# A change to a kernel

A Trainium2 kernel in raw Bass. Each change is traced through the code before it is run; then its result is given, and at the end why.

## The inputs

From the reference program:

~~~python
kernel_name = 'mk_adaln_d2_jaxref_r8_f3b044'
~~~

The reference program's inputs, by name, type and shape:

~~~text
L0_attn_x: float32 [32, 256, 128]
L0_attn_W_qkv: float32 [384, 128]
L0_attn_b_qkv: float32 [384]
L0_attn_W_out: float32 [128, 128]
L0_attn_b_out: float32 [128]
L0_ffn_Wr: float32 [128, 8]
L0_ffn_W1: float32 [8, 128, 512]
L0_ffn_W2: float32 [8, 512, 128]
L0_c: float32 [32, 128]
L0_wmod: float32 [128, 768]
L1_attn_ln_scale: float32 [128]
L1_attn_ln_bias: float32 [128]
L1_attn_wq: float32 [128, 128]
L1_attn_wk: float32 [128, 128]
L1_attn_wv: float32 [128, 128]
L1_ffn_rms_w: float32 [128]
L1_ffn_gate_w: float32 [8, 128]
L1_ffn_W1: float32 [8, 128, 512]
L1_ffn_b1: float32 [8, 512]
L1_ffn_W2: float32 [8, 512, 128]
L1_ffn_b2: float32 [8, 128]
L1_c: float32 [32, 128]
L1_wmod: float32 [128, 768]
~~~

## The kernel

This version passes the check below. Parts that the changes do not touch are left out, as marked.

~~~python
from contextlib import ExitStack
import concourse.bass as bass
from concourse import mybir
F32 = mybir.dt.float32
BF16 = mybir.dt.bfloat16
I32 = mybir.dt.int32
ACT = mybir.ActivationFunctionType
ALU = mybir.AluOpType
AX = mybir.AxisListType
P = 128
B, S, D = 32, 256, 128
NT = S // P
GROUP = 2
GT = GROUP * NT
HELD = 4
H, HD = 16, 8
HH = H // 2
E, F = 8, 512
# ... lines 19 to 25 left out
W = D + 4
BASE, GATE, WX = W, W + D, W + 2 * D
# ... lines 28 to 36 left out
NB = S // BLOCK
BROW = 64
SA, CA, GA, SB, CB, GB = range(6)
# ... lines 40 to 44 left out
EXP_SCALE = {0: (1.0, 2.0 ** -0.5), 1: (1.0, 1.0)}
# ... lines 46 to 50 left out
        self.handle, self.per = handle, per
    def after(self, b, n=None):
        return 2 * self.per + b * self.per + (self.per if n is None else n)
# ... lines 54 to 58 left out
    def start(self, eng):
        for h in self.handles:
            for x in h if isinstance(h, list) else [h]:
                eng.sem_inc(x, self.step * self.begun)
    def of(self, k):
        return self.step * (k + 1 + self.begun)
class Chain:
    def __init__(self, eng, handle):
        self.eng, self.handle, self.base, self.n = eng, handle, 0, 0
# ... lines 68 to 71 left out
    def mark(self, ins):
        ins.then_inc(self.handle, 1)
        self.n += 1
    def settle(self):
        if self.meanwhile:
            work, self.meanwhile = self.meanwhile, None
            work()
        self.eng.wait_ge(self.handle, self.base + self.n)
# ... lines 80 to 92 left out
def build(nc, a, out):
    with ExitStack() as ctx:
        def sb(name, shape, dt=F32):
            return ctx.enter_context(nc.sbuf_tensor(name, shape, dt))
# ... lines 97 to 117 left out
        token_ids = sb("token_ids", [P, B, NT])
# ... lines 119 to 123 left out
        qs_bias = sb("qs_bias", [P, 1])
# ... lines 125 to 138 left out
        X = [sb(f"X{u}", [P, NT, D]) for u in range(2)]
        XR = [sb(f"XR{u}", [P, NT, D]) for u in range(2)]
        X1 = [sb(f"X1{u}", [P, NT, D]) for u in range(2)]
        st = sb("st", [P, NT, 6])
        mv = [sb(f"mv{u}", [P, NT, 2]) for u in range(2)]
        rs = [sb(f"rs{u}", [P, NT]) for u in range(2)]
        xn = [sb(f"xn{u}", [P, NT, D]) for u in range(2)]
# ... lines 146 to 152 left out
        mneg = sb("mneg", [P, 2, NT, 2, HH], BF16)
        mrow = [sb(f"mrow{u}", [2 * HH, S], BF16) for u in range(2)]
        probs = [sb(f"probs{n}", [P, 2, NT, S]) for n in range(4)]
        heads = [sb(f"heads{n}", [P, S]) for n in range(2)]
        rsum = sb("rsum", [P, NT, HH])
        On = [sb(f"On{u}", [P, NT, H, HD]) for u in range(2)]
        OnT = sb("OnT", [P, S])
        yT = sb("yT", [P, S])
# ... lines 161 to 166 stand in the diff
        xb = [sb(f"xb{u}", [P, NT, D]) for u in range(2)]
        gb_row = [sb(f"gb_row{u}", [P, 1, D]) for u in range(2)]
        ga_rows = [sb(f"ga_rows{u}", [P, 2 * D]) for u in range(2)]
        wv_ga = [sb(f"wv_ga{u}", [P, 2 * D]) for u in range(2)]
        h2 = sb("h2", [P, HELD, NT, W])
        h3 = sb("h3", [P, HELD, NT, WX])
        h2T = sb("h2T", [P, S])
        eps_col = sb("eps_col", [P, 2])
        lg = sb("lg", [P, GT, E])
        rt = sb("rt", [P, 8, GT, E])
        r1 = sb("r1", [P, 16, GT])
        sel = sb("sel", [P, GT + 1, E], BF16)
        slot_in = [sb(f"slot_in{u}", [P, 2, GT], I32) for u in range(2)]
        run = sb("run", [P, E])
# ... lines 181 to 201 left out
        Bp = [ctx.enter_context(nc.psum_tensor(f"B{n}", [P, 2, NT, S], F32)) for n in range(2)]
        M0 = ctx.enter_context(nc.psum_tensor("M0", [P, 512], F32))
# ... lines 204 to 207 left out
        loads = [
# ... lines 209 to 213 left out
            (token_ids[:, :, :], a["token_ids"]),
# ... lines 215 to 219 left out
        stack_rows = [(stack[u][first:first + n, :, :, :], a[rows].bitcast(BF16))
                      for u in range(2) for rows, first, n in (("block_rows", BROW, 2 * NB), ("max_rows", MROW, 2))]
# ... lines 222 to 226 left out
        with nc.Block() as block:
            @block.sync
            def _(sp):
                for dst, src in loads:
                    sp.dma_start(dst, src).then_inc(loaded, 16)
                sp.wait_ge(stack_zero, 2)
                for dst, src in stack_rows:
                    sp.dma_start(dst, src).then_inc(stack_loaded, 16)
# ... lines 235 to 246 left out
            def _(act):
                act.wait_ge(loaded, 16 * len(loads))
                act.activation(silu[:, :, :], cT[:, :, :], ACT.Exp, scale=-1.0).then_inc(set_act, 1)
# ... lines 250 to 264 left out
            def _(dve):
# ... lines 266 to 272 left out
                for u in range(2):
                    ch.mark(dve.memset(slots_of(vals[u])[:, :, :, :, HD], 1.0))
                ch.mark(dve.memset(ones_row[:, :], 1.0))
                ch.mark(dve.memset(eps_col[:, 0:1], EPS))
                ch.mark(dve.memset(eps_col[:, 1:2], EPS_IN))
                ch.mark(dve.memset(ones_col[:, :, :], 1.0))
                ch.mark(dve.memset(h3[:, :, :, :], 0.0))
                ch.mark(dve.memset(sel[:, :, :], 0.0))
                dve.wait_ge(loaded, 16 * len(loads))
                ch.mark(dve.tensor_copy(run[:, :], region_row[:, :]))
                ch.mark(dve.tensor_tensor(wq[:, :, :], wq[:, :, :], scale_row[:, :, :], ALU.mult))
                ch.mark(dve.tensor_tensor(qs_bias[:, :], qk_bias[:, 0:1], q_scale[:, 0:1], ALU.mult))
# ... lines 285 to 287 left out
                dve.tensor_tensor(silu[:, :, :], silu[:, :, :], cT[:, :, :], ALU.mult).then_inc(ready, 1)
                for l in range(2):
# ... lines 290 to 294 left out
                    ch.mark(dve.tensor_copy(m[:, :, :].rearrange("p j b -> p (j b)"), M0[:, 0:6 * B]))
                    ch.mark(dve.tensor_copy(mod_sb[:, 0:512], am))
# ... lines 297 to 302 left out
                    for j in (GA, GB):
                        for g, t in ((m[:, j, :], qk[:, 0, 0:B]), (mod_sb[:, j * D:(j + 1) * D], qk[0:B, 1, 0:D])):
                            ch.link(dve.tensor_scalar(t, g, 0.0, 2.0, ALU.is_ge, ALU.mult))
                            ch.link(dve.tensor_scalar(t, t, -1.0, None, ALU.add))
                            ch.link(dve.scalar_tensor_tensor(out=g, in0=g, scalar=-1.0, in1=g, op0=ALU.mult, op1=ALU.max))
                            dve.scalar_tensor_tensor(out=g, in0=g, scalar=0.25, in1=t, op0=ALU.max, op1=ALU.mult)\
# ... lines 309 to 312 left out
                ch.link(dve.tensor_scalar(gob[:, :], modT[0][:, GA, :], out_bias[:, 0:1], None, ALU.mult))
        for layer in range(2):
            with nc.cleanup_on_exit():
                attention(nc, layer, locals())
            with nc.cleanup_on_exit():
                experts(nc, layer, locals())
LEAD, LAG = 3, 5
BUFFER = (0, 1, 1, 1, 0, 1, 0, 1)
HOLD = 4
def run_ticks(tick):
    for i in range(-LEAD, B + LAG):
        tick(lambda off, n=2: (i + off, (i + off) // n, (i + off) % n) if 0 <= i + off < B else None)
def held(at, off):
    return (*at(off), *at(off, HELD)[1:])
def group_done(at, off):
# ... lines 328 to 336 stand in the diff
        "wq wk wv wo qk_bias q_scale modT gob gate_w ln_cols".split())
    before_tri, ones_b, rev_iota, mod_rows, gathered, x_view, region_row = (g[n] for n in
        "before_tri ones_b rev_iota mod_rows gathered x_view region_row".split())
    gate_rows, ga_rows, wv_ga, wv_id = (g[n] for n in "gate_rows ga_rows wv_ga wv_id".split())
    gb_row, ones_col, Y, expert_out, XR, a, w1, w2, b1, b2 = (g[n] for n in
        "gb_row ones_col Y expert_out XR a w1 w2 b1 b2".split())
    n_choice = CHOICES[l]
    mod = modT[l]
# ... lines 345 to 348 left out
    def signals(*names, per=1):
        return [signal(n, per) for n in names]
# ... lines 351 to 359 left out
    stack_in = Transfers([[sem(f"stack_in{u}{h}") for h in range(2)] for u in range(2)], len(PRODUCTS))
    m_in = Transfers([[sem(f"m_in{u}{h}") for h in range(2)] for u in range(2)], 1)
    x1_out = transfers("x1_out", 1)
    gate_in = transfers("gate_in", 1, n=HELD)
    scat_out = transfers("rows_out", NT * n_choice, 0, n=HELD)
    def scattered_before(eng, q, v):
        if not (isinstance(q, int) and q == 0):
            eng.wait_ge(scat_out[v], scat_out.of(q - 1))
# ... lines 368 to 374 stand in the diff
    mT_read, b_exp, o_read = signal("mT_read", 2), signal("b_exp", HH), signal("o_read", 2)
    xn_T, qk_proj, v_proj, on_T, y_proj, y_T, h2_T, logits, pos = signals(
        "xn_T", "qk_proj", "v_proj", "on_T", "y_proj", "y_T", "h2_T", "logits", "pos")
    a_scores, m_T, b_scores, pv, o_T = (signal("a_scores", H), signal("m_T", 2), signal("b_scores", HH),
                                        signal("pv", 4), signal("o_T", 2))
    h2_ready, = signals("h2_ready")
    qk_high, qk_rem, qk_mid, split = signals("qk_high", "qk_rem", "qk_mid", "split")
    if l == 1:
        h3_ready = signal("h3_ready", 1)
        x2_ready, h_rows, base_ready, h_stats, h_rsqrt, rms_stats, rms_rsqrt, wv_ready = signals(
            "x2_ready", "h_rows", "base_ready", "h_stats", "h_rsqrt", "rms_stats", "rms_rsqrt", "wv_ready")
    dve_order, act_order, pool_order = sem("dve_order"), sem("act_order"), sem("pool_order")
    def start(eng, *sigs):
        for s in sigs:
            eng.sem_inc(s.handle, 2 * s.per)
    with nc.Block() as block:
        @block.sync
        def _(sp):
            def rows_of(view, b):
                return view[bass.ds(b, 1)].rearrange("o p t d -> (o p) t d")
            def mod_of(layer, b, first, n):
                return mod_rows[layer][bass.ds(b, 1), first * D:(first + n) * D]\
                    .rearrange("o (j d) -> o j d", j=n).broadcast_to([P, n, D])
            def load_front(b, k, u):
                if l == 0:
                    sp.wait_ge(xn_ready.handle, xn_ready.after(b - 2))
                    sp.dma_start(X[u][:, :, :], rows_of(x_view[0], b)).then_inc(x_in[u], 16)
                else:
                    sp.wait_ge(h_rows.handle, h_rows.after(b - 2))
                    sp.wait_ge(x2_out[u], x2_out.of(k - 1))
                    sp.dma_start(X[u][:, :, :], rows_of(x_view[1], b)).then_inc(x_in[u], 16)
                    for c in range(2):
                        sp.dma_start(Y[u][:, c, :, :], rows_of(y_view[c], b)).then_inc(front_in[u], 16)
                    sp.dma_start(front_rows[u][:, 0:2, :], mod_of(1, b, SA, 2)).then_inc(front_in[u], 16)
                    sp.dma_start(gb_row[u][:, :, :], mod_of(0, b, GB, 1)).then_inc(front_in[u], 16)
            def load_back(b, k, u):
                sp.wait_ge(h2_ready.handle, h2_ready.after(b - 2))
                if l == 0:
                    sp.dma_start(XR[u][:, :, :], rows_of(x_view[0], b)).then_inc(back_in[u], 16)
                sp.dma_start(back_rows[u][:, 1:3, :], mod_of(l, b, SB, 2)).then_inc(back_in[u], 16)
            def store_x2(b, k, u):
                sp.wait_ge(x2_ready.handle, x2_ready.after(b))
                sp.dma_start(rows_of(x_view[2], b), X[u][:, :, :]).then_inc(x2_out[u], 16)
            def load_x2(b, k, u):
                sp.wait_ge(base_ready.handle, base_ready.after(b - 2))
# ... lines 420 to 424 left out
            def stack_up(b, k, u, half):
                if half == 0:
                    sp.wait_ge(split.handle, split.after(b))
# ... lines 428 to 433 left out
            def stack_max(b, k, u, half):
                sp.wait_ge(mT_read.handle, mT_read.after(b, half + 1))
                sp.dma_start(stack[u][MROW:MROW + 2, HH * half:HH * half + HH, 0, :], mrow[half][:, :])\
                    .then_inc(m_in[u][half], 16)
            def load_gate(b, k, u, q, v):
                scattered_before(sp, q, v)
                sp.dma_start(h3[:, v, :, GATE:WX], mod_rows[1][bass.ds(b, 1), GB * D:(GB + 1) * D]
                             .rearrange("o (j d) -> o j d", j=1).broadcast_to([P, NT, D])).then_inc(gate_in[v], 16)
            def store_x1(b, k, u):
                sp.wait_ge(x1_ready.handle, x1_ready.after(b))
                sp.dma_start(rows_of(x_view[1 + 2 * l], b), X1[u][:, :, :]).then_inc(x1_out[u], 16)
# ... lines 445 to 451 left out
            def tick(at):
# ... lines 453 to 465 left out
                if at(-2):
                    if l:
                        load_gate(*held(at, -2))
# ... lines 469 to 476 left out
            for dst, src in weights:
                sp.dma_start(dst, src).then_inc(weights_in, 16)
# ... lines 479 to 483 left out
        def _(pool):
            start(pool, split, h2_ready, *([wv_ready, x2_ready] if l else []))
            ch = Chain(pool, pool_order)
            def low_part(b, k, u):
                pool.wait_ge(qk_mid.handle, qk_mid.after(b))
                pool.tensor_tensor(parts[u][:, :, 2, :], rem[:, :, :], parts[u][:, :, 1, :], ALU.subtract)\
                    .then_inc(split.handle, 1)
            def add_experts(b, k, u):
# ... lines 492 to 495 left out
                ch.link(pool.tensor_tensor(y[:, 0, :, :], y[:, 0, :, :], gb_row[u][:, :, :].broadcast_to([P, NT, D]), ALU.mult))
                pool.tensor_tensor(X[u][:, :, :], X[u][:, :, :], y[:, 0, :, :], ALU.add).then_inc(x2_ready.handle, 1)
            def gate_values(b, k, u):
                pool.wait_ge(ga_in[u], ga_in.of(k))
                pool.wait_ge(v_proj.handle, v_proj.after(b - 2))
                pool.tensor_tensor(wv_ga[u][:, :], wv_id[:, :], ga_rows[u][:, :], ALU.mult).then_inc(wv_ready.handle, 1)
            def modulate(b, k, u, q, v):
                pool.wait_ge(xn2_ready.handle, xn2_ready.after(b))
                pool.wait_ge(back_in[u], back_in.of(k))
                scattered_before(pool, q, v)
                ch.link(pool.tensor_tensor(h2[:, v, :, 0:D], xn2[:, :, :],
                                           back_rows[u][:, CB - GA:CB - GA + 1, :].broadcast_to([P, NT, D]), ALU.mult))
                pool.tensor_tensor(h2[:, v, :, 0:D], h2[:, v, :, 0:D],
                                   back_rows[u][:, SB - GA:SB - GA + 1, :].broadcast_to([P, NT, D]), ALU.add)\
                    .then_inc(h2_ready.handle, 1)
            def scatter(b, k, u, q, v):
                pool.wait_ge(slots_ready.handle, slots_ready.after(k))
# ... lines 513 to 515 left out
                for c in range(n_choice):
                    for t in range(NT):
                        place = slot_in[v // GROUP][:, c, u * NT + t:u * NT + t + 1]
                        pool.indirect_dma_start(gathered[l], bass.IndirectOffsetOnAxis(ap=place, axis=0),
                                                (h3 if l else h2)[:, v, t, :], None).then_inc(scat_out[v], 16)
            def tick(at):
# ... lines 522 to 525 left out
                if at(-2):
                    modulate(*held(at, -2))
                if at(-5):
                    scatter(*held(at, -5))
                if l and at(3):
                    add_experts(*at(3))
            run_ticks(tick)
            for v in range(HELD):
# ... lines 534 to 542 stand in the diff
                act.wait_ge(ready.handle, ready.after(b))
                ch.link(act.activation(dst, var, ACT.Ln, bias=eps))
                act.activation(dst, dst, ACT.Exp, scale=-0.5).then_inc(sig.handle, 1)
            def first_rsqrt(b, k, u):
                rsqrt_of(b, mv[u][:, :, 1], rs[u][:, :], stats, rsqrt)
            def inner_rsqrt(b, k, u):
                rsqrt_of(b, mv[u][:, :, 1], rs[u][:, :], h_stats, h_rsqrt, eps_col[:, 1:2])
            def second_rsqrt(b, k, u):
# ... lines 551 to 556 stand in the diff
                act.activation(hT[u][:, :], M0[:, 0:S], ACT.Identity,
                               bias=ln_cols[:, 1:2] if l else mod[:, SA, bass.ds(b, 1)],
                               scale=ln_cols[:, 0:1] if l else mod[:, CA, bass.ds(b, 1)]).then_inc(h_ready.handle, 1)
            def high_part(b, k, u):
                act.wait_ge(qk_proj.handle, qk_proj.after(b))
                for half in range(2):
                    act.wait_ge(stack_in[u][half], stack_in.of(k - 1))
                src, dst = Bp[0][:, 0, :, :], parts[u][:, :, 0, :]
                if l:
                    ins = act.activation(dst, src, ACT.Copy)
                else:
                    ch.mark(act.activation(dst[:, 0, :], src[:, 0, :], ACT.Identity, bias=qs_bias[:, 0:1]))
                    ins = act.activation(dst[:, 1, :], src[:, 1, :], ACT.Identity, bias=qk_bias[:, 1:2])
                ins.then_inc(qk_high.handle, 1)
            def mid_part(b, k, u):
                act.wait_ge(qk_rem.handle, qk_rem.after(b))
                act.activation(parts[u][:, :, 1, :], rem[:, :, :], ACT.Copy).then_inc(qk_mid.handle, 1)
            def values(b, k, u):
# ... lines 575 to 578 left out
                act.activation(slots_of(vals[u])[:, :, :, :, 0:HD], v.rearrange("p t (q h d) -> p t q h d", q=2, h=HH),
                               ACT.Copy).then_inc(v_ready.handle, 1)
            def max_rows(b, k, u, half):
                act.wait_ge(m_T.handle, m_T.after(b, half + 1))
                act.wait_ge(m_in[1 - u][half], m_in.of(k - 1 + u))
                act.activation(mrow[half][:, :], M0b[0:2 * HH, 2 * S:3 * S], ACT.Copy).then_inc(mT_read.handle, 1)
            def exps(b, k, u, c):
# ... lines 586 to 588 left out
                act.activation(probs[c % 4][:, :, :, :], Bp[BUFFER[c]][:, :, :, :], ACT.Exp,
                               scale=EXP_SCALE[l][c // 4]).then_inc(b_exp.handle, 1)
            def head_sums(b, k, u, s):
                act.wait_ge(pv.handle, pv.after(b, 2 * s + 2))
                act.wait_ge(o_T.handle, o_T.after(b - 1, s + 1))
                act.activation(heads[s][:, :], M1[:, 0:S], ACT.Copy).then_inc(o_read.handle, 1)
            def read_on(b, k, u):
                act.wait_ge(on_T.handle, on_T.after(b))
                act.activation(OnT[:, :], M0[:, 0:S], ACT.Copy).then_inc(onT_read.handle, 1)
            def read_y(b, k, u):
                act.wait_ge(y_proj.handle, y_proj.after(b))
                act.activation(yT[:, :], M0[:, S:2 * S], ACT.Identity, bias=gob[:, bass.ds(b, 1)],
                               scale=mod[:, GA, bass.ds(b, 1)]).then_inc(y_read.handle, 1)
            def second_h(b, k, u):
                act.wait_ge(h2_T.handle, h2_T.after(b))
                if l:
                    act.activation(h2T[:, :], M0[:, 0:S], ACT.Identity, scale=ln_cols[:, 2:3]).then_inc(h2T_read.handle, 1)
                else:
                    act.activation(h2T[:, :], M0[:, 0:S], ACT.Copy).then_inc(h2T_read.handle, 1)
            def weights(b, k, u):
                act.wait_ge(w_den.handle, w_den.after(k))
                if l:
                    act.activation(rt[:, 4, :, :], rt[:, 3, :, :], ACT.Exp).then_inc(w_exp.handle, 1)
                else:
                    act.activation(r1[:, 5, :], r1[:, 4, :], ACT.Exp).then_inc(w_exp.handle, 1)
            def tick(at):
# ... lines 615 to 617 left out
                def layer(n, step, off):
                    if l == n and at(off):
                        step(*at(off))
                def step(f, off, *args):
                    if at(off):
                        f(*at(off), *args)
                chunk(0)
                step(head_sums, -2, 1)
                step(second_h, -3)
                layer(0, first_rsqrt, 2)
# ... lines 628 to 641 stand in the diff
                if group_done(at, -4):
# ... lines 643 to 660 stand in the diff
            def aggregate(st, mv, sig=None):
                ch.settle_apart()
                for t in range(NT):
                    ins = dve.bn_aggr(mv[:, t, :], st[:, t, :])
                    if t < NT - 1 or sig is None:
                        ch.mark(ins)
                ch.settle()
                if sig is not None:
                    ins.then_inc(sig.handle, 1)
            def moments(x, st, mv, sig):
                for t in range(NT):
                    ch.mark(dve.bn_stats(st[:, t, :], x[:, t, :]))
                aggregate(st, mv, sig)
            def normed(x, mv, rs, dst, sig):
                for t in range(NT):
                    ins = dve.tensor_scalar(dst[:, t, :], x[:, t, :], mv[:, t, 0:1], rs[:, t:t + 1],
                                            ALU.subtract, ALU.mult)
                    if t < NT - 1:
                        ch.mark(ins)
                ins.then_inc(sig.handle, 1)
                ch.settle()
# ... lines 682 to 698 stand in the diff
                                          front_rows[u][:, CA:CA + 1, :].broadcast_to([P, NT, D]), ALU.mult))
                ch.link(dve.tensor_tensor(xn[u][:, :, :], xn[u][:, :, :],
                                          front_rows[u][:, SA:SA + 1, :].broadcast_to([P, NT, D]), ALU.add))
            def inner_stats(b, k, u):
                moments(xn[u], st, mv[u], h_stats)
            def inner_norm(b, k, u):
                dve.wait_ge(h_rsqrt.handle, h_rsqrt.after(b))
                normed(xn[u], mv[u], rs[u], xn[u], xn_ready)
            def remainder(b, k, u):
                dve.wait_ge(qk_high.handle, qk_high.after(b))
                dve.wait_ge(split.handle, split.after(b - 1))
                src, high = Bp[0][:, 0, :, :], parts[u][:, :, 0, :]
                if l:
                    ins = dve.tensor_tensor(rem[:, :, :], src, high, ALU.subtract)
                else:
                    ch.mark(dve.scalar_tensor_tensor(out=rem[:, 0, :], in0=src[:, 0, :], scalar=qs_bias[:, 0:1],
                                                     in1=high[:, 0, :], op0=ALU.add, op1=ALU.subtract))
                    ins = dve.scalar_tensor_tensor(out=rem[:, 1, :], in0=src[:, 1, :], scalar=qk_bias[:, 1:2],
                                                   in1=high[:, 1, :], op0=ALU.add, op1=ALU.subtract)
                ins.then_inc(qk_rem.handle, 1)
            def row_max(b, k, u, h):
# ... lines 720 to 722 left out
                dve.tensor_reduce(mx[u][:, h, :], A[h % 2][:, :, :], AX.X, ALU.max).then_inc(a_max.handle, 1)
            def split_max(b, k, u, half):
# ... lines 725 to 727 left out
                ch.link(dve.tensor_scalar(mneg[:, half, :, 0, :], v, -1.0, None, ALU.mult))
                dve.scalar_tensor_tensor(out=mneg[:, half, :, 1, :], in0=v, scalar=-1.0, in1=mneg[:, half, :, 0, :],
                                         op0=ALU.mult, op1=ALU.subtract).then_inc(m_split.handle, 1)
            def normalise(b, k, u, s):
                dve.wait_ge(o_T.handle, o_T.after(b, s + 1))
                if s == 0:
                    if l:
                        dve.wait_ge(x1_ready.handle, x1_ready.after(b - 2))
# ... lines 736 to 740 left out
                dve.tensor_tensor(On[u][:, :, HH * s:HH * s + HH, :], o[:, :, :, 0:HD],
                                  rsum[:, :, :].unsqueeze(3).broadcast_to([P, NT, HH, HD]), ALU.mult)\
                    .then_inc(o_norm.handle, 1)
            def x1_of(u, v):
                return h3[:, v, :, BASE:BASE + D] if l else X1[u][:, :, :]
            def gated_base(b, k, u):
                dve.wait_ge(x2_in[u], x2_in.of(k))
                dve.wait_ge(v_ready.handle, v_ready.after(b))
                dve.wait_ge(x1_ready.handle, x1_ready.after(b - 2))
                dve.tensor_tensor(xb[u][:, :, :], XR[u][:, :, :],
                                  M0[:, :].rearrange("p (t n) -> p t n", t=NT)[:, :, D:2 * D], ALU.add)\
                    .then_inc(base_ready.handle, 1)
            def residual(b, k, u, q, v):
                if l:
                    scattered_before(dve, q, v)
                    dve.wait_ge(base_ready.handle, base_ready.after(b))
                    dve.wait_ge(o_norm.handle, o_norm.after(b))
                    dve.tensor_tensor(x1_of(u, v), On[u][:, :, :, :].rearrange("p t h d -> p t (h d)"), xb[u][:, :, :],
                                      ALU.add).then_inc(x1_ready.handle, 1)
                else:
                    dve.wait_ge(back_in[u], back_in.of(k))
                    dve.wait_ge(x1_out[u], x1_out.of(k - 1))
                    dve.wait_ge(y_T.handle, y_T.after(b))
                    dve.tensor_tensor(X1[u][:, :, :], XR[u][:, :, :], M0[:, 0:S].rearrange("p (t d) -> p t d", t=NT),
                                      ALU.add).then_inc(x1_ready.handle, 1)
# ... lines 766 to 775 stand in the diff
                    ch.mark(dve.bn_stats(st2[:, t, :], h2[:, v, t, 0:D]))
# ... lines 777 to 788 stand in the diff
                ch.link(dve.tensor_tensor(cand, eq, rev_iota[:, :, :], ALU.mult))
                ch.link(dve.tensor_reduce(idx, cand, AX.X, ALU.max))
                ch.link(dve.tensor_tensor(dst, rev_iota[:, :, :], idx.unsqueeze(2).broadcast_to([P, GT, E]),
                                          ALU.is_equal))
            def read_logits(b, k, u):
                dve.wait_ge(logits.handle, logits.after(b))
                dve.tensor_copy(lg[:, u * NT:u * NT + NT, :], M0[:, LG:LG + NT * E].rearrange("p (t e) -> p t e", t=NT))\
                    .then_inc(logits_read.handle, 1)
            def group_rows(v):
                return (h3 if l else h2)[:, v - (GROUP - 1):v + 1, :, :].rearrange("p v t w -> p (v t) w")
            def choose_first(b, k, u, q, v):
                row = group_rows(v)
                ch.mark(dve.tensor_scalar(row[:, :, TOKEN], token_ids[:, bass.ds(b - (GROUP - 1), GROUP), :]
                                          .rearrange("p o t -> p (o t)"), 1.0, None, ALU.mult))
                dve.wait_ge(logits_read.handle, logits_read.after(b))
                first_of(lg[:, :, :], r1[:, 0, :], rt[:, 0, :, :], rt[:, 1, :, :], row[:, :, REV], rt[:, 2, :, :])
                if l:
                    dve.wait_ge(pos.handle, pos.after(k - 1))
                    dve.tensor_copy(sel[:, 0:GT, :], rt[:, 2, :, :]).then_inc(sel_ready.handle, 1)
                    dve.tensor_tensor(rt[:, 3, :, :], lg[:, :, :], r1[:, 0, :].unsqueeze(2).broadcast_to([P, GT, E]),
                                      ALU.subtract).then_inc(w_den.handle, 1)
            def choose_second(b, k, u, q, v):
                ch.link(dve.scalar_tensor_tensor(out=rt[:, 3, :, :], in0=rt[:, 2, :, :], scalar=-BIG, in1=lg[:, :, :],
                                                 op0=ALU.mult, op1=ALU.add))
                first_of(rt[:, 3, :, :], r1[:, 2, :], rt[:, 0, :, :], rt[:, 1, :, :], r1[:, 3, :], rt[:, 4, :, :])
                dve.wait_ge(pos.handle, pos.after(k - 1))
                dve.tensor_tensor(sel[:, 0:GT, :], rt[:, 2, :, :], rt[:, 4, :, :], ALU.add).then_inc(sel_ready.handle, 1)
                dve.tensor_tensor(r1[:, 4, :], r1[:, 2, :], r1[:, 0, :], ALU.subtract).then_inc(w_den.handle, 1)
            def weigh_choices(b, k, u, q, v):
                row = group_rows(v)
                dve.wait_ge(w_exp.handle, w_exp.after(k))
                if l:
                    ch.link(dve.tensor_reduce(r1[:, 6, :], rt[:, 4, :, :], AX.X, ALU.add))
                    ch.mark(dve.reciprocal(row[:, :, W0], r1[:, 6, :]))
                else:
                    ch.link(dve.tensor_scalar(r1[:, 6, :], r1[:, 5, :], 1.0, None, ALU.add))
                    ch.link(dve.reciprocal(row[:, :, W0], r1[:, 6, :]))
                    ch.mark(dve.tensor_tensor(row[:, :, W1], r1[:, 5, :], row[:, :, W0], ALU.mult))
            def place(b, k, u, q, v):
                dve.wait_ge(pos.handle, pos.after(k))
                ch.settle()
                ch.link(dve.tensor_tensor(rt[:, 5, :, :], M0[:, PS:PS + GT * E].rearrange("p (t e) -> p t e", t=GT),
                                          run[:, :].unsqueeze(1).broadcast_to([P, GT, E]), ALU.add))
                dve.tensor_tensor(run[:, :], run[:, :], M0[:, PS + GT * E:PS + GT * E + E], ALU.add)\
                    .then_inc(pos_read.handle, 1)
                for c in range(n_choice):
                    ch.link(dve.tensor_tensor(rt[:, 6 + c, :, :], rt[:, 2 + 2 * c, :, :], rt[:, 5, :, :], ALU.mult))
                for c in range(n_choice):
                    ch.mark(dve.tensor_reduce(r1[:, 8 + c, :], rt[:, 6 + c, :, :], AX.X, ALU.add))
                ch.settle()
                dve.wait_ge(pos_read.handle, pos_read.after(k))
                dve.tensor_copy(slot_in[v // GROUP][:, 0:n_choice, :], r1[:, 8:8 + n_choice, :]).then_inc(slots_ready.handle, 1)
            def tick(at):
# ... lines 842 to 850 left out
                def layer(n, step, off):
                    if l == n and at(off):
                        step(*at(off))
# ... lines 854 to 856 left out
                def rows(n, step, off):
                    if l == n and at(off):
                        step(*held(at, off))
                def group(n, step, off):
                    if l == n and group_done(at, off):
                        step(*held(at, off))
                step(split_max, -1, 1)
                maxima(0, 1)
# ... lines 865 to 871 stand in the diff
                maxima(5, 1)
                step(read_logits, -3)
                rows(1, residual, -2)
                maxima(6, 1)
# ... lines 876 to 888 stand in the diff
                rows(0, residual, -2)
# ... lines 890 to 907 stand in the diff
            start(pe, xn_T, qk_proj, v_proj, on_T, y_proj, y_T, h2_T, logits, pos, a_scores, m_T, b_scores, pv, o_T)
            def turn(tiles, ready, b, sig):
                pe.wait_ge(ready.handle, ready.after(b))
                for t in range(NT):
                    ins = pe.transpose(M0[:, t * P:(t + 1) * P], tiles[t], ident[:, :])
                ins.then_inc(sig.handle, 1)
            def by_tile(x):
                return [x[:, t, 0:D] for t in range(NT)]
            def turn_h2(b, k, u, q, v):
                turn(by_tile((h3 if l else h2)[:, v, :, :]), h3_ready if l else h2_ready, b, h2_T)
            def project_qk(b, k, u):
                pe.wait_ge(h_ready.handle, h_ready.after(b))
                pe.wait_ge(qk_rem.handle, qk_rem.after(b - 1))
                pe.wait_ge(b_exp.handle, b_exp.after(b - 2, 1))
# ... lines 922 to 945 left out
            def scores_b(b, k, u, c, hold):
                if c % 4 == 0:
                    pe.wait_ge(m_in[u][c // 4], m_in.of(k))
                if c == HOLD:
                    if hold is None:
                        pe.wait_ge(b_exp.handle, b_exp.after(b, 1))
                    else:
                        pe.wait_ge(qk_rem.handle, qk_rem.after(hold))
                else:
                    last = [d for d in range(c) if BUFFER[d] == BUFFER[c]]
                    pe.wait_ge(b_exp.handle, b_exp.after(b, last[-1] + 1) if last else b_exp.after(b - 1, HH + c - 1))
# ... lines 957 to 965 left out
            def weigh(b, k, u, g):
                s, q = g // 2, g % 2
                if g == 0:
                    pe.wait_ge(v_ready.handle, v_ready.after(b))
                pe.wait_ge(b_exp.handle, b_exp.after(b, 2 * g + 2))
# ... lines 971 to 979 left out
            def turn_heads(b, k, u, s):
                pe.wait_ge(o_read.handle, o_read.after(b, s + 1))
# ... lines 982 to 984 left out
            def project_out(b, k, u):
                pe.wait_ge(onT_read.handle, onT_read.after(b))
                pe.matmul(M0[:, S:2 * S], wo[:, :], OnT[:, :], start=True, stop=True).then_inc(y_proj.handle, 1)
            def gate(b, k, u):
                pe.wait_ge(h2T_read.handle, h2T_read.after(b))
                for t in range(NT):
                    ins = pe.matmul(M0[:, LG + t * E:LG + (t + 1) * E], h2T[:, t * P:(t + 1) * P], gate_w[:, l, :],
                                    start=True, stop=True)
                ins.then_inc(logits.handle, 1)
            def count(b, k, u):
                pe.wait_ge(sel_ready.handle, sel_ready.after(k))
                pe.matmul(M0[:, PS:PS + (GT + 1) * E], before_tri[:, :], sel[:, :, :].rearrange("p t e -> p (t e)"),
                          start=True, stop=False)
                for n in range(1, GT + 1):
                    ins = pe.matmul(M0[:, PS + n * E:PS + (GT + 1) * E], ones_b[:, :],
                                    sel[:, 0:GT + 1 - n, :].rearrange("p t e -> p (t e)"), start=False, stop=(n == GT))
# ... lines 1001 to 1003 left out
            def tick(at):
# ... lines 1005 to 1008 left out
                def m0_read(*uses):
                    for sig, off, *n in uses:
                        if at(off):
                            pe.wait_ge(sig.handle, sig.after(at(off)[0], *n))
# ... lines 1013 to 1015 left out
                        scores_b(*at(-1), c, at(1)[0] if at(1) else None)
                def heads_step(step, off, g):
                    if at(off):
                        step(*at(off), g)
                a_pass(0, 1)
                chunk(0)
                a_pass(2)
                heads_step(weigh, -2, 3)
                if at(-3):
                    m0_read((h_ready, 1), (mT_read, -1, 1), (mT_read, -2, 2))
                    turn_h2(*held(at, -3))
                a_pass(3)
                chunk(1)
                if at(1):
                    project_qk(*at(1))
                a_pass(4)
                heads_step(turn_heads, -2, 1)
                a_pass(5)
                if at(-3):
                    gate(*at(-3))
                chunk(2)
                a_pass(6)
                if at(-1):
                    m0_read((logits_read, -3), (h_ready, 1), (mT_read, -1, 1))
# ... lines 1040 to 1043 left out
                if at(0):
                    m0_read((mT_read, -1, 2), (h_ready, 1))
                    project_v(*at(0))
                a_pass(8)
                if at(-2) and l == 0:
                    m0_read((v_ready, 0), (mT_read, -1, 2), (logits_read, -3))
# ... lines 1050 to 1056 left out
                if at(-2) and l == 0:
                    turn([yT[:, t * P:(t + 1) * P] for t in range(NT)], y_read, at(-2)[0], y_T)
# ... lines 1059 to 1062 left out
                if group_done(at, -4):
                    m0_read(*[(x1_ready, -2)] * (l == 0), (base_ready if l else v_ready, 0), (logits_read, -3))
# ... lines 1065 to 1070 left out
                if at(0):
                    if group_done(at, -4):
                        pe.wait_ge(pos_read.handle, pos_read.after(at(-4)[1]))
                    else:
                        m0_read(*[(x1_ready, -2)] * (l == 0), (base_ready if l else v_ready, 0))
                    turn_max(*at(0), 0)
                chunk(7)
                if at(2):
                    m0_read((mT_read, 0, 1), (h_ready, 1))
                    turn(by_tile(xn[at(2)[2]]), xn_ready, at(2)[0], xn_T)
            run_ticks(tick)
def experts(nc, l, g):
    extra = [g["probs"][u][:, :, 0, :] for u in range(2)]
    (ident, a, region_row, tile_iota, run, run_i, cnt_i, n_tiles, tile_base, reached, tile_tab,
     tile_e, tile_row, tile_rev, first_choice, row_weight, row_dest, w1, w2, b1, b2, w1s, w2s, row_end, xt, xtT, hid, yt, A, Bp,
     M0, M1, ln_cols, gathered, expert_out) = (g[n] for n in (
        "ident a region_row tile_iota run run_i cnt_i n_tiles tile_base reached tile_tab "
        "tile_e tile_row tile_rev first_choice row_weight row_dest w1 w2 b1 b2 w1s w2s row_end xt xtT hid yt A Bp "
        "M0 M1 ln_cols gathered expert_out").split())
# ... lines 1090 to 1093 left out
    def signals(*names):
        return [Signal(sem(n), 1) for n in names]
# ... lines 1096 to 1108 left out
    with nc.Block() as block:
# ... lines 1110 to 1164 left out
        def _(dve):
# ... lines 1166 to 1168 left out
            dve.tensor_copy(run_i[:, :], run[:, :]).then_inc(run_ready, 1)
# ... lines 1170 to 1198 left out
            def stage_w2(s, k, u, e):
                dve.wait_ge(second.handle, second.after(s - 2))
                dve.tensor_scalar(w2s[u][:, :, :], w2[:, bass.ds(e, 1), :, :].rearrange("p o f d -> p (o f) d"),
                                  1.0, None, ALU.mult).then_inc(w2_staged.handle, 1)
# ... lines 1203 to 1210 left out
            def route(s, k, u):
# ... lines 1212 to 1214 left out
                if l == 0:
# ... lines 1216 to 1222 left out
                    dve.scalar_tensor_tensor(out=row_dest[s % HELD][:, :], in0=is_first[:, 1, :], scalar=float(B * S),
                                             in1=x[:, :, TOKEN - D], op0=ALU.mult, op1=ALU.add).then_inc(routed.handle, 1)
                else:
                    ch.mark(dve.tensor_scalar(w[:, 0, :], x[:, :, W0 - D], 1.0, None, ALU.mult))
                    scattered_before(dve, s)
                    dve.tensor_scalar(row_dest[s % HELD][:, :], x[:, :, TOKEN - D], 1.0, None, ALU.mult).then_inc(routed.handle, 1)
            def read_y(s, k, u):
# ... lines 1230 to 1236 left out
                if l:
# ... lines 1238 to 1244 left out
                    ins = dve.tensor_tensor(y[:, :, :], y[:, :, :], extra[u][:, :, 0:D], ALU.add)
# ... lines 1246 to 1273 left out
        def _(act):
# ... lines 1275 to 1279 left out
            def activate(s, k, u):
# ... lines 1281 to 1285 left out
                else:
                    e = act.value_load(tile_e[0:1, bass.ds(s, 1)], min_val=0, max_val=E - 1)
                    for f in range(FC):
                        ins = act.activation(hid[u][:, f, :], src[:, f, :], ACT.Silu,
                                             bias=b1[:, bass.ds(e, 1), f:f + 1].rearrange("p o f -> p (o f)"))
# ... lines 1291 to 1305 left out
        def _(pe):
# ... lines 1307 to 1315 left out
            def to_hidden(s, k, u):
# ... lines 1317 to 1319 left out
                dst = Bp[u][:, :, :, :].rearrange("p j t s -> p (j t) s")
# ... lines 1321 to 1346 left out
def inputs_of(x):
# ... lines 1348 to 1365 left out
    rows = np.zeros((2, NB, H, 2, S))
    for part, q_side, k_side in ((0, in_block * pos, side), (1, -in_block, side * pos)):
        rows[part, :, :, 0] = np.tile(slope, 2)[None, :, None] * q_side[:, None, :]
# ... lines 1369 to 1419 left out
~~~

## The check

Each version is built for the chip and then run in the instruction-level simulator with its race detector on. The run must end, and the outputs must be finite and agree with the reference within bounds. A version can fail by a data race, a semaphore race, a deadlock, NaN or inf, wrong values, a read of memory that it has not written, or a refusal by the build. The simulator fills memory that was never written with NaN and refuses most reads of bytes that still belong to an earlier tile. The race detector takes semaphore waits and drains, with what follows from them, as order. Queue order serves between TensorE's matmuls and transposes, except in the row-tile case below; on another engine it does not order a compute instruction's write after an earlier compute instruction's read, whatever the distance. It also counts as data races, when nothing orders them, two engines on one PSUM bank and 32-partition quadrant, reads included; two matmuls from different row tiles of one tiling mode into one bank and quadrant; and two Pool instructions in which different Q7 cores both read or both write the same 16 partitions, the cores being counted from each operand's start partition. A wait on an engine's compute instruction covers its earlier compute instructions. Most reads of SBUF or PSUM bytes last written under another tensor's name are refused, padding included.

## Change 1, to the kernel above

~~~diff
--- before.py
+++ after.py
@@ -161,6 +161,8 @@
         st2 = sb("st2", [P, NT, 6])
         mv2 = sb("mv2", [P, NT, 2])
         rs2 = sb("rs2", [P, NT])
+        shift = [sb(f"shift{u}", [P, NT]) for u in range(2)]
+        shift2 = sb("shift2", [P, NT])
         xn2 = sb("xn2", [P, NT, D])
         front_rows = [sb(f"front_rows{u}", [P, 3, D]) for u in range(2)]
         back_rows = [sb(f"back_rows{u}", [P, 3, D]) for u in range(2)]
@@ -328,9 +330,9 @@
     return at(off) and at(off)[2] == GROUP - 1
 def attention(nc, l, g):
     (X, XR, X1, st, mv, rs, xn, hT, rem, parts, stack, vals, mx, mneg, mrow, probs, heads, rsum, On, OnT, yT,
-     st2, mv2, rs2, xn2, front_rows, back_rows, xb, qs_bias, h2, h3, h2T, eps_col, lg, rt, r1, sel, slot_in, token_ids, run) = (g[n] for n in (
+     st2, mv2, rs2, shift, shift2, xn2, front_rows, back_rows, xb, qs_bias, h2, h3, h2T, eps_col, lg, rt, r1, sel, slot_in, token_ids, run) = (g[n] for n in (
         "X XR X1 st mv rs xn hT rem parts stack vals mx mneg mrow probs heads rsum On OnT yT "
-        "st2 mv2 rs2 xn2 front_rows back_rows xb qs_bias h2 h3 h2T eps_col lg rt r1 sel slot_in token_ids run").split())
+        "st2 mv2 rs2 shift shift2 xn2 front_rows back_rows xb qs_bias h2 h3 h2T eps_col lg rt r1 sel slot_in token_ids run").split())
     A, Bp, M0, M1, M0b, ident, ident_b, slope_ident, dist = (g[n] for n in
         "A Bp M0 M1 M0b ident ident_b slope_ident dist".split())
     wq, wk, wv, wo, qk_bias, q_scale, modT, gob, gate_w, ln_cols = (g[n] for n in
@@ -368,7 +370,7 @@
     y_view = expert_out[0][0:2 * B * S, :].rearrange("(c b t p) d -> c b p t d", c=2, b=B, p=P)
     stats, xn_ready, x1_ready, stats2, xn2_ready, logits_read, slots_ready, pos_read = signals(
         "stats", "xn_ready", "x1_ready", "stats2", "xn2_ready", "logits_read", "slots_ready", "pos_read")
-    sel_ready, w_den = signals("sel_ready", "w_den")
+    sel_ready, w_den, shifted, shifted2 = signals("sel_ready", "w_den", "shifted", "shifted2")
     a_max, o_norm, m_split = signal("a_max", H), signal("o_norm", 2), signal("m_split", 2)
     rsqrt, h_ready, v_ready, onT_read, y_read, rsqrt2, h2T_read, w_exp = signals(
         "rsqrt", "h_ready", "v_ready", "onT_read", "y_read", "rsqrt2", "h2T_read", "w_exp")
@@ -534,9 +536,9 @@
                 pool.wait_ge(scat_out[v], scat_out.of(B // HELD - 1))
         @block.scalar
         def _(act):
-            start(act, rsqrt, h_ready, v_ready, onT_read, y_read, rsqrt2, h2T_read, w_exp, mT_read, b_exp, o_read, qk_high, qk_mid)
+            start(act, xn2_ready, h_rows if l else xn_ready, rsqrt, h_ready, v_ready, onT_read, y_read, rsqrt2, h2T_read, w_exp, mT_read, b_exp, o_read, qk_high, qk_mid)
             if l == 1:
-                start(act, h_rsqrt, rms_rsqrt)
+                start(act, h_rsqrt, rms_rsqrt, h3_ready)
             ch = Chain(act, act_order)
             act.preload_act_table_set("natural_log_exp_and_others")
             def rsqrt_of(b, var, dst, ready, sig, eps=eps_col[:, 0:1]):
@@ -551,6 +553,27 @@
                 rsqrt_of(b, mv2[:, :, 1], rs2[:, :], stats2, rsqrt2)
             def rms_rsqrt_of(b, k, u):
                 rsqrt_of(b, mv2[:, :, 1], rs2[:, :], rms_stats, rms_rsqrt, eps_col[:, 1:2])
+            def normed(x, scale, dst, sig, bias=None):
+                for t in range(NT):
+                    if bias is None:
+                        ins = act.activation(dst[:, t, :], x[:, t, :], ACT.Copy, scale=scale[:, t:t + 1])
+                    else:
+                        ins = act.activation(dst[:, t, :], x[:, t, :], ACT.Identity, bias=bias[:, t:t + 1],
+                                             scale=scale[:, t:t + 1])
+                    if t < NT - 1:
+                        ch.mark(ins)
+                ins.then_inc(sig.handle, 1)
+            def first_norm(b, k, u):
+                act.wait_ge(shifted.handle, shifted.after(b))
+                act.wait_ge(xn_T.handle, xn_T.after(b - 2))
+                normed(X[u], rs[u], xn[u], h_rows if l else xn_ready, shift[u])
+            def second_norm(b, k, u, q, v):
+                act.wait_ge(shifted2.handle, shifted2.after(b))
+                act.wait_ge(h2_ready.handle, h2_ready.after(b - 1))
+                normed(h3[:, v, :, BASE:BASE + D] if l else X1[u][:, :, :], rs2, xn2, xn2_ready, shift2)
+            def rms_norm(b, k, u, q, v):
+                act.wait_ge(rms_rsqrt.handle, rms_rsqrt.after(b))
+                normed(h2[:, v, :, 0:D], rs2, h3[:, v, :, 0:D], h3_ready)
             def first_h(b, k, u):
                 act.wait_ge(xn_T.handle, xn_T.after(b))
                 act.wait_ge(v_proj.handle, v_proj.after(b - 2))
@@ -628,14 +651,18 @@
                 chunk(1)
                 step(high_part, 1)
                 chunk(2)
+                layer(0, first_norm, 2)
                 layer(1, first_rsqrt, 2)
                 step(max_rows, -1, 1)
                 step(mid_part, 1)
                 chunk(3)
                 step(values, 0)
+                layer(1, first_norm, 2)
                 layer(1, second_rsqrt, -2)
                 layer(0, read_on, -2)
                 chunk(4)
+                if l and at(-2):
+                    second_norm(*held(at, -2))
                 layer(0, read_y, -2)
                 step(head_sums, -1, 0)
                 chunk(5)
@@ -643,18 +670,22 @@
                     weights(*at(-4))
                 layer(0, second_rsqrt, -2)
                 chunk(6)
+                if l == 0 and at(-2):
+                    second_norm(*held(at, -2))
                 layer(1, inner_rsqrt, 2)
                 layer(1, rms_rsqrt_of, -2)
+                if l and at(-2):
+                    rms_norm(*held(at, -2))
                 step(max_rows, 0, 0)
                 chunk(7)
                 step(first_h, 2)
             run_ticks(tick)
         @block.vector
         def _(dve):
-            start(dve, stats, xn_ready, x1_ready, stats2, xn2_ready, logits_read, slots_ready, pos_read,
+            start(dve, stats, shifted, shifted2, x1_ready, stats2, logits_read, slots_ready, pos_read,
                   sel_ready, w_den, a_max, o_norm, m_split, qk_rem)
             if l == 1:
-                start(dve, h_rows, h_stats, rms_stats, h3_ready, base_ready)
+                start(dve, xn_ready, h_stats, rms_stats, base_ready)
             ch = Chain(dve, dve_order)
             if l == 1:
                 ch.link(dve.tensor_copy(run[:, :], region_row[:, :]))
@@ -682,17 +713,18 @@
             def first_stats(b, k, u):
                 dve.wait_ge(x_in[u], x_in.of(k))
                 moments(X[u], st, mv[u], stats)
-            def first_norm(b, k, u):
+            def shift_of(mv, rs, dst, sig):
+                dve.scalar_tensor_tensor(out=dst[:, :], in0=mv[:, :, 0], scalar=-1.0, in1=rs[:, :], op0=ALU.mult,
+                                         op1=ALU.mult).then_inc(sig.handle, 1)
+            def first_shift(b, k, u):
                 dve.wait_ge(rsqrt.handle, rsqrt.after(b))
-                dve.wait_ge(xn_T.handle, xn_T.after(b - 2))
-                normed(X[u], mv[u], rs[u], xn[u], xn_ready)
+                shift_of(mv[u], rs[u], shift[u], shifted)
+            def second_shift(b, k, u):
+                dve.wait_ge(rsqrt2.handle, rsqrt2.after(b))
+                shift_of(mv2, rs2, shift2, shifted2)
             def added_stats(b, k, u):
                 dve.wait_ge(x2_ready.handle, x2_ready.after(b))
                 moments(X[u], st, mv[u], stats)
-            def outer_norm(b, k, u):
-                dve.wait_ge(rsqrt.handle, rsqrt.after(b))
-                dve.wait_ge(xn_T.handle, xn_T.after(b - 2))
-                normed(X[u], mv[u], rs[u], xn[u], h_rows)
             def modulate_rows(b, k, u):
                 dve.wait_ge(h_rows.handle, h_rows.after(b))
                 ch.link(dve.tensor_tensor(xn[u][:, :, :], xn[u][:, :, :],
@@ -766,10 +798,6 @@
             def second_stats(b, k, u, q, v):
                 dve.wait_ge(x1_ready.handle, x1_ready.after(b))
                 moments(x1_of(u, v), st2, mv2, stats2)
-            def second_norm(b, k, u, q, v):
-                dve.wait_ge(rsqrt2.handle, rsqrt2.after(b))
-                dve.wait_ge(h2_ready.handle, h2_ready.after(b - 1))
-                normed(x1_of(u, v), mv2, rs2, xn2, xn2_ready)
             def rms_moments(b, k, u, q, v):
                 dve.wait_ge(h2_ready.handle, h2_ready.after(b))
                 for t in range(NT):
@@ -777,12 +805,6 @@
                 aggregate(st2, mv2)
                 ch.link(dve.tensor_tensor(mv2[:, :, 0], mv2[:, :, 0], mv2[:, :, 0], ALU.mult))
                 dve.tensor_tensor(mv2[:, :, 1], mv2[:, :, 1], mv2[:, :, 0], ALU.add).then_inc(rms_stats.handle, 1)
-            def rms_norm(b, k, u, q, v):
-                dve.wait_ge(rms_rsqrt.handle, rms_rsqrt.after(b))
-                ch.mark(dve.tensor_scalar(h3[:, v, 0, 0:D], h2[:, v, 0, 0:D], rs2[:, 0:1], None, ALU.mult))
-                ch.settle()
-                dve.tensor_scalar(h3[:, v, 1, 0:D], h2[:, v, 1, 0:D], rs2[:, 1:2], None, ALU.mult)\
-                    .then_inc(h3_ready.handle, 1)
             def first_of(src, top, eq, cand, idx, dst):
                 ch.link(dve.tensor_reduce(top, src, AX.X, ALU.max))
                 ch.link(dve.tensor_tensor(eq, src, top.unsqueeze(2).broadcast_to([P, GT, E]), ALU.is_equal))
@@ -865,7 +887,7 @@
                 maxima(1, 1)
                 layer(0, first_stats, 2)
                 maxima(2, 2)
-                layer(0, first_norm, 2)
+                layer(0, first_shift, 2)
                 layer(1, added_stats, 2)
                 maxima(4, 1)
                 step(normalise, -2, 1)
@@ -876,13 +898,14 @@
                 step(remainder, 1)
                 group(0, choose_first, -3)
                 rows(1, second_stats, -2)
-                layer(1, outer_norm, 2)
                 maxima(7, 1)
+                layer(1, first_shift, 2)
                 step(split_max, 0, 0)
                 maxima(8, 1)
-                layer(1, modulate_rows, 2)
                 layer(1, gated_base, 0)
                 maxima(9, 1)
+                layer(1, second_shift, -2)
+                layer(1, modulate_rows, 2)
                 group(0, choose_second, -3)
                 group(1, choose_first, -3)
                 maxima(10, 1)
@@ -890,18 +913,16 @@
                 layer(1, inner_stats, 2)
                 maxima(11, 1)
                 rows(0, second_stats, -2)
-                rows(1, second_norm, -2)
                 maxima(12, 1)
                 step(normalise, -1, 0)
                 group(l, weigh_choices, -4)
+                layer(0, second_shift, -2)
                 maxima(13, 1)
                 rows(1, rms_moments, -2)
                 group(l, place, -4)
                 maxima(14, 1)
-                rows(0, second_norm, -2)
                 layer(1, inner_norm, 2)
                 maxima(15, 1)
-                rows(1, rms_norm, -2)
             run_ticks(tick)
         @block.tensor
         def _(pe):
~~~

### Trace

1. The hunks in order.
 - Allocation: new `shift[u]` and `shift2`, `[P, NT]` fp32 (8 bytes a partition each).
 - Unpacking: `shift shift2` enter both the target tuple and the name string after `rs2`.
 - Signals: `shifted`, `shifted2` are added.
 - Scalar start: takes over `xn2_ready`, `h_rows` or `xn_ready`, and for l=1 `h3_ready`.
 - Scalar functions: `normed`, `first_norm`, `second_norm`, `rms_norm` write `xn[u]`, `xn2`, `h3[:, v, :, 0:D]`.
 - Scalar tick: places these after chunks 2, 3, 4 and 6.
 - Vector start: drops the moved signals, adds `shifted`, `shifted2`, keeps `xn_ready` for l=1.
 - Vector functions: `first_shift` and `second_shift` replace the norms; `outer_norm`, `second_norm`, `rms_norm` go.
 - Vector tick: shifts are placed; `modulate_rows` moves behind `gated_base`.

2. Names and start values. The tuple order `rs2, shift, shift2, xn2` matches the string. For l=0, `xn_ready` is incremented only by scalar `first_norm`; for l=1 only by vector `inner_norm`, and that engine starts it. `h_rows` and `h3_ready` exist only for l=1, and `h_rows if l else xn_ready` reads nothing undefined at l=0. Each moved signal has one starting and one incrementing engine, with 2 at start and 1 per b. For b=0, `xn_T.after(-2)` is 2 - 2 + 1 = 1, met by the start. For b=31, `shifted.after(31)` is 34 = 2 + 32. Counts agree.

3. Operands. `scalar_tensor_tensor` takes `mv[:, :, 0]` and `rs`, both `[128, 2]` in SBUF from partition 0, so the start quadrants are equal. The activations take `scale` and `bias` as `[P,1]` columns, which the Trainium skill's ScalarE page allows; it also says cheap functions such as copy and identity sit in every table set. Copy is used without a bias pointer. All destinations are fp32 SBUF. Legal by what is printed.

4. Values: is -mean·rs as bias the same result? scale·x + bias = rs·x - mean·rs. The skill gives one fused fp32 multiply-add with a single rounding. The difference from subtract-then-multiply is of fp32 rounding size. `rms_norm` has no mean, and uses scale only. The arithmetic closes.

5. `first_norm`, inputs. Layer 0, b=4, u=0: `moments` ends in `stats`; scalar `first_rsqrt` waits it and increments `rsqrt`; vector `first_shift` waits `rsqrt.after(b)`, reads `mv[0]`, `rs[0]`, writes `shift[0]`, increments `shifted`; scalar waits `shifted.after(b)`. That round trip also covers scalar's own write of `rs[0]`, and the `x_in` wait that vector made before reading X. In layer 1 the vector engine waited `x2_ready` in `added_stats`, so the pool's sum into X is ordered too.

6. `first_norm`, overwrites. Does `xn[0]` of b=4 land over a live tile? `xn_T.after(2)` shows PE has read b=2, and in layer 1 the vector writes to it preceded `xn_ready`, which PE waited. X[0] is reloaded behind `xn_ready.after(b-2)` (l=0) or `h_rows.after(b-2)` (l=1), now scalar increments on the last of two activations, covering the earlier one. `shift[0]` of b=6 is written after `rsqrt.after(6)`, a scalar instruction later than `first_norm(4)`.

7. `rs[u]` is now read by scalar and rewritten by scalar; queue order does not serve for that. Layer 0: `first_rsqrt(6)` waits `stats.after(6)`; vector waited `x_in`; that load waited `xn_ready.after(4)`, the very norm that read `rs[0]`. Layer 1: `inner_rsqrt(b)` waits `h_stats`, behind `modulate_rows`, which waits `h_rows.after(b)`. Its following `first_rsqrt(b+2)` depends on the `h_rows`-gated load and on `stats`, which comes after vector's `inner_norm(b)`. Ordered.

8. `mv[u]`, read and written by vector. Layer 1: `first_shift` reads the mean, `inner_stats` rewrites it. `modulate_rows` between them waits `h_rows`, behind scalar's wait on `shifted`. Layer 0: the `x_in` chain of step 7 includes `shifted(b)`. The single `st`: its last `bn_aggr` is covered by `first_shift` waiting `rsqrt`, as `first_norm` waited before.

9. `rs2`, `mv2`, `st2`, `shift2` are single. Layer 0, b=10 in tick 12 and b=11 in tick 13. Can `second_stats(11)` overwrite `mv2` while `second_shift(10)` still reads? Tick 13 on vector runs `normalise(-2, 1)` first, which waits `o_T.after(11, 2)`; PE's `turn_heads` waits `o_read.after(11, 2)`; scalar's `head_sums(-2, 1)` opens tick 13, behind `second_norm(10)`, which waited `shifted2.after(10)`. So the read is over. The same path puts `stats2(11)` behind `second_norm(10)`, so `second_rsqrt(11)` may write `rs2`. `shift2` of b=11 follows `rsqrt2(11)`, itself behind that norm. The last trip, b=31, has no successor.

10. Layer 1 uses `rs2` twice. `rms_rsqrt_of(b)` waits `rms_stats`, behind `rms_moments` waiting `h2_ready.after(b)`, behind pool `modulate` waiting `xn2_ready.after(b)`, the scalar norm that read `rs2`. The same path includes `shifted2(b)`, so `rms_moments` may rewrite `mv2`. `rms_norm` waits `rms_rsqrt.after(b)`, the completion of its own producer. The next `second_rsqrt` is again behind `o_T`, and `mv2`'s last write is behind scalar's wait on `rms_stats`.

11. Outer buffers. `X1[u]` (l=0): `residual(b+2)` waits `y_T.after(b+2)`, behind `y_read` from scalar two ticks after `second_norm(b)`. `xn2`: the wait `h2_ready.after(b-1)` moved along with the norm. `h3[:, v, :, 0:D]`: the scatter of b-4 is over because vector's `residual` did `scattered_before(dve, q, v)` and leads to `stats2`, then to scalar; PE's older reads were followed by `second_h` waiting `h2_T`. `h2[:, v]`: pool rewrites it only after `xn2_ready(b+4)`, later on scalar than `rms_norm(b)`. The new scatter of `h3` follows `h3_ready` through PE, logits and `slots_ready`.

12. Cycles. Layer 0: `first_norm` after chunk 2 needs `first_shift`, which follows `maxima(2, 2)`; `rsqrt` came after chunk 0. `second_norm` after chunk 6 needs `second_shift`, behind `normalise(-1, 0)` (needs scalar `head_sums(-1, 0)`, before chunk 5) and `weigh_choices` (needs `weights`, before chunk 6). All earlier on scalar.

13. Layer 1: `first_norm` needs `first_shift` after `maxima(7, 1)`; before it vector needs `qk_high` and `rsqrt`, both earlier on scalar. `second_rsqrt` follows, needing `second_stats`, which is before `first_shift` on vector. `second_norm` after chunk 4 needs `second_shift` after `maxima(9, 1)`; `gated_base` needs `v_ready` from `values`, earlier. `modulate_rows` now stands behind `second_shift` and needs only `h_rows`. `rms_norm` follows `rms_rsqrt_of`, which already waited there. One unseen part: PE lines around 1050 to 1062 place a_pass 9 and the turn of the first heads; a cycle would need that turn ahead of a_pass 9. The printed vector order has `normalise(-1, 0)` only after `maxima(12, 1)`.

14. PSUM. No new access touches PSUM. `gated_base` reads M0 after `v_ready`, and PE's next writes still wait `base_ready`; moving it before `modulate_rows` only advances it.

15. Removed `ch.settle` calls. The old `normed` also settled earlier marks. `weigh_choices` marks are settled in `place`, and other printed producers use `ch.link`, a settle of their own, or signals. `act_order` gets scalar marks and scalar waits only.

16. Weighing. No fault was found. The riskiest new access is scalar rewriting `rs2` after its own norm read it, closed by `normalise` waiting `o_T`, which hangs on scalar's later `o_read`. The remaining doubt is PE's unprinted order in layer 1. The forecast is a pass.

Verdict before the run: it passes the check (chance of passing: 86 in 100).

### Result

The version failed with a data race.

~~~text
PsumBankConflict: PSUM bank conflict (core 0): PE WRITE(M0) and the earlier DVE READ(M0) both use PSUM bank 6, partitions 0-31, and nothing orders them: the earlier instruction is DVE instruction #1636 and engine PE is only synchronized with DVE instructions through #1634.
Prior Instruction I-7531 : DVE TensorTensor wait:S[L0_dve_order]>=712 out=[dt.float32@run_set:[[8, 128], [1, 8]]] in=[dt.float32@run_set:[[8, 128], [1, 8]], dt.float32@M0_set+432:[[512, 128], [1, 8]]] op=AluOpType.add  update:S[L0_pos_read]++1
Current Instruction I-14264 :  PE Matmult wait:S[L0_h2_ready]>=34 out=[dt.float32@M0_set:[[512, 128], [1, 128]]] in=[dt.float32@ident_set:[[128, 128], [1, 128]], dt.float32@h2_set+792:[[1056, 128], [1, 128]]] start_tensor_calc=True stop_tensor_calc=True is_transpose=True tile_size=(128, 128) tile_position=(0, 0) 
~~~

## Trying a fix

The message names PE's `turn_h2` transpose, waiting `L0_h2_ready` >= 34 = 2 + 32, so b=31, against `place`'s M0 read that increments `pos_read` (DVE #1636). PE knows DVE only through #1634. The pair is `place` of b=29, k=14 in tick 33 and `turn_h2(31)` in tick 34. Formerly vector's `second_norm(31)` stood behind `place`, so `xn2_ready` and `h2_ready` covered the read. Now scalar signals, behind `second_shift(31)`, which precedes `place`. PE's own `pos_read` wait sits under `if at(0)`, false in tick 33. Layer 1 has the same slip: scalar `h3_ready` rests on `rms_moments`, also before `place`. A repair must make PE wait for `place` of the previous tick before `turn_h2`; placed there, one wait serves both layers and leaves the norms on scalar.

~~~diff
--- before.py
+++ after.py
@@ -1045,4 +1045,6 @@
                 if at(-3):
                     m0_read((h_ready, 1), (mT_read, -1, 1), (mT_read, -2, 2))
+                    if group_done(at, -5):
+                        pe.wait_ge(pos_read.handle, pos_read.after(at(-5)[1]))
                     turn_h2(*held(at, -3))
                 a_pass(3)
~~~

In tick 34 `at(-5)` is b=29, k=14, so PE waits `pos_read` >= 17, the increment on DVE #1636, which covers both M0 reads of `place`. In earlier ticks the wait repeats one already made. `place(14)` needs only PE's `count` of tick 33, so no cycle arises, and the increment to 18 follows a later `count`. The remaining risk is a second lost order in layer 1, hidden so far; the printed chains show none. Chance of passing: 84 in 100.

The patched version passed the check.

The pass confirms that the wait orders this pair, a cure; layer 1's share was not tested alone, and the patched version was not run on a chip. It holds `turn_h2(31)` until the two M0 reads of `place` with k=14 are done; the rest of that `place` may still overlap it. Taking the `pos_read` wait out of `if at(0)`, so that it also runs in tick 33, is another candidate, which was not run. The forecast's "needs only PE's `count`" is false: vector reaches `place` behind other waits too, `w_exp` among them, and `place` calls `ch.settle()`. None of these closed a cycle, since the patched run ended.

## Why change 1 failed

The deciding rule is the check's: two engines on one bank and quadrant need order, whatever the columns. The Trainium skill's PSUM page says the same of trn2, where an overlap raises `PSUM_COLLISION` and spoils reads; whether these two overlap in time there is not run. Before the change `rows(0, second_norm, -2)` followed `group(l, place, -4)` on the vector engine, and its signal carried the order to PE.

The trace in hindsight. Step 14 stopped short. Its sentence "No new access touches PSUM." is true, but it looked for new accesses and not for order that the removed vector work had supplied to old ones. Step 15 counted the removed `ch.settle` calls, but not what `xn2_ready` and `h3_ready` covered while the vector engine incremented them after `place`.

Step 9 dismissed the end with "The last trip, b=31, has no successor". That holds for `rs2`, but no step ran PE through the ticks after b=31. With `at(1)`, `at(-1)` and `at(-2)` empty in tick 34, the `m0_read` before `turn_h2` waits for nothing, and PE's order with `place` rests on `h2_ready`. Tracing that signal back through `modulate`, scalar `second_norm` and `second_shift`, and comparing the printed vector order with `group(l, place, -4)`, shows the read left out. M0 is `[P, 512]` fp32, one bank, so different columns did not help.

Step 16 put its doubt on PE's order in layer 1; the fault met first was in layer 0, and the patched version needed nothing else to pass.

To carry over. When a signal's increment moves to another engine or ahead of other work, list the earlier instructions of the old engine that its wait also covered, and check that something still orders each one that conflicts with work behind the wait. Do so in every tick, the drain ticks included, where waits guarded by `at(...)` drop out.
